# A change to a kernel

A Trainium2 kernel in raw Bass. Each change is traced through the code before it is run; then its result is given, and at the end why.

## The inputs

From the reference program:

~~~python
kernel_name = 'mk_xattn_ffn_d2_seqx_r4_8ca3ec'
~~~

The reference program's inputs, by name, type and shape:

~~~text
x: float32 [64, 128, 256]
ctx_1024: float32 [64, 128, 256]
L0_xattn_Wq: float32 [256, 256]
L0_xattn_bq: float32 [256]
L0_xattn_Wk: float32 [256, 256]
L0_xattn_bk: float32 [256]
L0_xattn_Wv: float32 [256, 256]
L0_xattn_bv: float32 [256]
L0_xattn_Wo: float32 [256, 256]
L0_xattn_bo: float32 [256]
L0_ffn_ln1_w: float32 [256]
L0_ffn_ln1_b: float32 [256]
L0_ffn_ln2_w: float32 [256]
L0_ffn_ln2_b: float32 [256]
L0_ffn_smha_sim: float32 [256, 8]
L0_ffn_smha_gates: float32 [8]
L0_ffn_q_proj: float32 [8, 256, 128]
L0_ffn_k_proj: float32 [8, 256, 128]
L0_ffn_v_proj: float32 [8, 256, 128]
L0_ffn_o_proj: float32 [8, 128, 256]
L0_ffn_moe_sim: float32 [256, 8]
L0_ffn_moe_gates: float32 [8]
L0_ffn_w1: float32 [8, 256, 256]
L0_ffn_w2: float32 [8, 256, 256]
L1_xattn_Wq: float32 [256, 256]
L1_xattn_bq: float32 [256]
L1_xattn_Wk: float32 [256, 256]
L1_xattn_bk: float32 [256]
L1_xattn_Wv: float32 [256, 256]
L1_xattn_bv: float32 [256]
L1_xattn_Wo: float32 [256, 256]
L1_xattn_bo: float32 [256]
L1_ffn_router_w: float32 [8, 256]
L1_ffn_router_b: float32 [8]
L1_ffn_expert_w: float32 [8, 256, 256]
L1_ffn_expert_b: float32 [8, 256]
~~~

## The kernel

This version passes the check below. Parts that the changes do not touch are left out, as marked.

~~~python
from collections import namedtuple
from contextlib import ExitStack
import numpy as np
import concourse.bass as bass
from concourse import mybir
F32 = mybir.dt.float32
F32R = mybir.dt.float32r
BF16 = mybir.dt.bfloat16
U32 = mybir.dt.uint32
I32 = mybir.dt.int32
ALU = mybir.AluOpType
ACT = mybir.ActivationFunctionType
AX = mybir.AxisListType
P = 128
C = 256
KT = C // P
H = 16
D = C // H
E = 8
HID = 128
UH = 4
UNITS = H // UH
LN_EPS = 1e-5
HIDDEN = 1e30
CHUNK = 8
# ... lines 26 to 31 stand in the diff
    return namedtuple("named", values)(*values.values())
def wait(eng, sem, value):
    if isinstance(value, int) and value <= 0:
        return
    eng.wait_ge(sem, value)
def is_(index, value):
    return isinstance(index, int) and index == value
def mm3(pe, out, left, right, first, last):
    pe.matmul(out, left[0], right[0], start=first, stop=False)
    pe.matmul(out, left[1], right[0], start=False, stop=False)
    return pe.matmul(out, left[0], right[1], start=False, stop=last)
class Signals:
    def __init__(self, nc, before=None):
        self.nc, self.before = nc, before
        self.stack, self.all = ExitStack(), []
    def sem(self, name):
        self.all.append(self.stack.enter_context(self.nc.semaphore(name)))
        return self.all[-1]
    def clear_before(self, sp):
        if self.before is not None:
            for sem in self.before.all:
                sp.sem_clear(sem)
# ... lines 54 to 69 stand in the diff
            bits = np.array([rest], np.float32).view(np.uint32) & np.uint32(0xFFFF0000)
            out.append(np.float64(bits.view(np.float32)[0]))
            rest = rest - out[-1]
        return out
    count_q, count_k = np.zeros((P, P)), np.zeros((P, P))
    for j in range(UNITS):
        half, quarter = k % 2 == j // 2, k % 4 == j
        more = 1.5 if j % 2 == j // 2 else 2.0
        for r, (mine, times) in enumerate(((half, 2.0), (quarter, more))):
# ... lines 79 to 96 stand in the diff
        "token": np.arange(N_SEQ)[None, :] * P + k[:, None],
        "tiles": np.tile(np.arange(N_SEQ + E), (P, 1)),
        "rank": np.tile(np.arange(E, 0, -1), (P, 2, 1)),
        "minus_half": np.full((P, 2), -0.5),
        "one": np.ones((P, 1)),
        "euler": np.full((P, 2, E), np.e),
    }
ROWS = [("L0_ffn_smha_gates", E), ("L0_ffn_moe_gates", E), ("L1_ffn_router_b", E)] + [
    (f"{L}_xattn_{n}", C) for L in ("L0", "L1") for n in ("bv", "bo")] + [
    (f"L0_ffn_{n}", C) for n in ("ln1_w", "ln1_b", "ln2_w", "ln2_b")]
FIRST_ROWS = 3 * E + 2 * C
COLUMNS = [(f"{L}_xattn_{n}", 1) for L in ("L0", "L1") for n in ("bq", "bk")] + [
    ("L0_ffn_smha_sim", E), ("L0_ffn_moe_sim", E), ("L1_ffn_router_w", E)]
def layouts(a):
    on_partitions = lambda w: w.reshape(KT, P, -1).transpose(1, 0, 2).reshape(P, -1)
    def score_order(w):
        return w.reshape(-1, UNITS, 2, 2, D).transpose(0, 2, 1, 3, 4).reshape(w.shape)
    def value_order(w):
        return w.reshape(-1, 2, 2, UH, D).transpose(0, 2, 1, 3, 4).reshape(w.shape)
    def output_order(w):
        return w.reshape(KT, 2, UH, D, C).transpose(0, 2, 1, 3, 4).reshape(C, C)
    def attention_weights(wq, wk, wv, wo):
        return np.concatenate([on_partitions(w) for w in (score_order(wq), score_order(wk), value_order(wv),
                                                          output_order(wo))], 1)
    a = dict(a)
    for L in ("L0", "L1"):
        for n in ("bq", "bk"):
            a[f"{L}_xattn_{n}"] = score_order(a[f"{L}_xattn_{n}"])
        a[f"{L}_xattn_bv"] = value_order(a[f"{L}_xattn_bv"])
    n_seq = a["ctx_1024"].shape[0]
    ctx = a["ctx_1024"].reshape(n_seq // 2, 2, P, KT, P).transpose(0, 4, 3, 1, 2).reshape(n_seq // 2, P, KT * 2 * P)
    L0, L1 = ([a[f"{L}_xattn_{n}"] for n in ("Wq", "Wk", "Wv", "Wo")] for L in ("L0", "L1"))
    qkv = np.concatenate([a[f"L0_ffn_{n}_proj"] for n in "qkv"], 2)
    columns = {**a, "L1_ffn_router_w": a["L1_ffn_router_w"].T}
    expert_b = a["L1_ffn_expert_b"].reshape(E * C)
    return {
        "x": a["x"], "ctx": ctx,
        "constants": np.concatenate([c.reshape(P, -1).astype(np.float32) for c in constants().values()], 1),
        "rows": np.concatenate([a[n] for n, _ in ROWS]),
        "columns": np.concatenate([on_partitions(columns[n]) for n, _ in COLUMNS], 1),
        "expert_b": expert_b,
        "weights0": attention_weights(*(w.T for w in L0)),
        "weights1": np.concatenate([on_partitions(w) for w in qkv] + [w for w in a["L0_ffn_o_proj"]], 1),
        "weights2": np.concatenate([on_partitions(w) for n in ("w1", "w2") for w in a[f"L0_ffn_{n}"]], 1),
        "weights3": attention_weights(*L1),
        "weights4": np.concatenate([on_partitions(w.T) for w in a["L1_ffn_expert_w"]], 1),
    }
def busy(pe, S, bank, count):
    for _ in range(count):
        pe.matmul(S.bank[bank], S.before16, S.before16.unsqueeze(1).broadcast_to([P, 4, P]), start=True, stop=True)
class Norm:
    def __init__(self, dve, step):
        self.dve, self.step, self.done = dve, step, 0
    def then(self, ins):
        self.done += 1
        ins.then_inc(self.step, 1)
        self.dve.wait_ge(self.step, self.done)
MEAN_STEPS, VAR_STEPS, SECOND_STEPS = 4, 7, 12
def mean_steps(chain, S, at):
# ... lines 156 to 181 left out
GROUP = 4
# ... lines 183 to 189 left out
    xT_ps = [S.bank[n].rearrange("p (k t) -> p k t", k=KT) for n in (0, 1)]
    dotsT_ps = [S.bank[n][0:E, 0:2 * P] for n in (6, 3)]
    dots_ps = [S.bank[n][:, 0:2 * GROUP * E].rearrange("p (s e) -> p s e", s=2 * GROUP) for n in (2, 7)]
    return xT_ps, dotsT_ps, dots_ps, S.bank[2][:, 0:E]
def sum_columns(pe, S, R, X):
    pe.wait_ge(X.ones_ready, 1)
    for k in range(KT):
        last = pe.matmul(route_banks(S)[3], X.ones[:], R.raw[:, k, :], start=k == 0, stop=k == KT - 1)
    last.then_inc(X.sums_made, 1)
def turn_x(pe, S, X, p):
    wait(pe, X.xT_kept, p - 1)
    for k in range(KT):
        for s in range(2):
            last = pe.transpose(route_banks(S)[0][p % 2][:, k, s * P:(s + 1) * P], S.x[:, 2 * p + s, k * P:(k + 1) * P],
                                S.ident[:])
    last.then_inc(X.xT_made, 1)
def dot_router(pe, S, R, X, p):
    pe.wait_ge(X.xT_kept, p + 1)
    wait(pe, X.dotsT_kept, p - 1)
    for k in range(KT):
        last = pe.matmul(route_banks(S)[1][p % 2], R.raw[:, k, :], X.xT[:, p % 2, k, :], start=k == 0, stop=k == KT - 1)
    last.then_inc(X.dotsT_made, 1)
def turn_dots(pe, S, X, p):
    pe.wait_ge(X.dotsT_kept, p + 1)
    if p < GROUP:
        pe.wait_ge(X.sums_kept, 1)
    for s in range(2):
        last = pe.transpose(route_banks(S)[2][p // GROUP % 2][:, 2 * (p % GROUP) + s, :],
                            X.dotsT[:, p % 2, s * P:(s + 1) * P], S.ident[0:E, 0:E])
    last.then_inc(X.dots_made, 1)
def keep_x(act, S, X, p):
    act.wait_ge(X.xT_made, p + 1)
    wait(act, X.dotsT_made, p - 1)
    act.activation(X.xT[:, p % 2], route_banks(S)[0][p % 2], ACT.Copy).then_inc(X.xT_kept, 1)
def keep_dots(act, S, X, p):
    act.wait_ge(X.dotsT_made, p + 1)
    wait(act, X.dots_made, p - 1)
    act.activation(X.dotsT[:, p % 2], route_banks(S)[1][p % 2], ACT.Copy).then_inc(X.dotsT_kept, 1)
def keep_sums(dve, S, X):
    dve.wait_ge(X.sums_made, 1)
    dve.tensor_copy(X.column_sums[:], route_banks(S)[3]).then_inc(X.sums_kept, 1)
    dve.wait_ge(X.sums_kept, 1)
def describe(dve, S, X, at):
    dve.scalar_tensor_tensor(S.rows[:, at, C], S.mean[:, at], -1.0, S.rstd[:, at], ALU.mult, ALU.mult).then_inc(X.meta, 1)
    dve.tensor_copy(S.rows[:, at, C + 1], S.rstd[:, at]).then_inc(X.meta, 1)
    dve.tensor_copy(S.rows[:, at, C + 3].bitcast(U32), S.token[:, at]).then_inc(X.meta, 1)
def offsets(dve, S, R, X, g):
    size = [P, 2 * GROUP, E]
    shift = S.rows[:, 2 * GROUP * g:2 * GROUP * (g + 1), C].unsqueeze(2).broadcast_to(size)
    over = lambda t: t.unsqueeze(1).broadcast_to(size)
    dve.wait_ge(X.meta, 3 if g < S.n_seq // (2 * GROUP) - 1 else 6)
    dve.tensor_tensor(X.offset[:], over(X.column_sums[:]), shift, ALU.mult).then_inc(X.offset_step, 1)
    dve.wait_ge(X.offset_step, 2 * g + 1)
    dve.tensor_tensor(X.offset[:], X.offset[:], over(R.bias[:]), ALU.add).then_inc(X.offset_step, 1)
    dve.wait_ge(X.offset_step, 2 * g + 2)
def attention(nc, S, L, ctx_dram, W, bias, counted, load_next, signals, first, next_norms, next_table, x_dram=None, R=None, X=None):
    NP = S.n_seq // 2
    early, late = slice(0, S.n_seq - 4), slice(S.n_seq - 2, S.n_seq)
# ... lines 248 to 254 stand in the diff
        sem = lambda name: signals.sem(f"{L}_{name}")
        normed = sb("normed", [P, 2, C])
        ctx_in = sb("ctx_in", [P, 2, KT * 2 * P])
        nT = [sb("nT_hi", [P, KT, 2 * P], F32R), sb("nT_lo", [P, KT, 2 * P], F32R)]
        cT = [sb("cT_hi", [P, 2, KT, 2 * P], F32R), sb("cT_lo", [P, 2, KT, 2 * P], F32R)]
        q_sb = sb("q", [P, KT, 2 * P])
        q_half = sb("q_half", [P, 2, KT, 2 * P])
        kT = sb("kT", [P, 2, KT, 2 * P])
        v_pad = sb("v_pad", [P, 2, 2, 2, 2 * UH, 32])
        probs = sb("probs", [P, UNITS, UH, P])
        probsT = sb("probsT", [P, UNITS, UH, P])
        neg_max = sb("neg_max", [P, UNITS, UH])
        sums, recip = sb("sums", [P, 2, KT, UH, 2]), sb("recip", [P, 2, KT, UH * 2])
        recip_wide = sb("recip_wide", [P, 2, KT, UH * 2 * D])
        o_raw, o_sb = sb("o_raw", [P, 2, 2, KT * P]), sb("o", [P, KT * P])
        oT = [sb("oT_hi", [P, 2, KT, P], F32R), sb("oT_lo", [P, 2, KT, P], F32R)]
        score_bank = [S.bank[u].rearrange("p (h k) -> p h k", h=UH) for u in range(UNITS)]
        pT_ps = [S.bank[n].rearrange("p (h k) -> p h k", h=UH) for n in (4, 0, 4, 4)]
        o_ps = S.bank[5].rearrange("p (z m q) -> p z m q", z=2, m=KT)
        nT_ps, k_ps = (S.bank[6].rearrange("p (k t) -> p k t", k=KT) for _ in range(2))
        v_ps = S.bank[6].rearrange("p (s c) -> p s c", s=2)
        q_ps = S.bank[7].rearrange("p (k t) -> p k t", k=KT)
        y_ps = S.bank[7].rearrange("p (s c) -> p s c", s=2)
        ctx_loaded = [sem("ctx_even_loaded"), sem("ctx_odd_loaded")]
        n_ready, bo_added, x_done = sem("n_ready"), sem("bo_added"), sem("x_done")
        tn_ready, nhi_ready, nlo_ready = sem("tn_ready"), sem("nhi_ready"), sem("nlo_ready")
        chi_ready, clo_ready = sem("chi_ready"), sem("clo_ready")
        q_made, k_made, v_made, y_made = sem("q_made"), sem("k_made"), sem("v_made"), sem("y_made")
        q_ready, kT_ready, v_ready, v_cleared = sem("q_ready"), sem("kT_ready"), sem("v_ready"), sem("v_cleared")
        halves_ready = sem("halves_ready")
        scores_ready, max_ready, exp_done = sem("scores_ready"), sem("max_ready"), sem("exp_done")
        pT_made, pT_ready, pv_done, o_kept = sem("pT_made"), sem("pT_ready"), sem("pv_done"), sem("o_kept")
        recip_done, recip_spread, recip_turned = sem("recip_done"), sem("recip_spread"), sem("recip_turned")
        o_done, o_ready, stats_done = sem("o_done"), sem("o_ready"), sem("stats_done")
        whi_ready, wlo_ready = sem("whi_ready"), sem("wlo_ready")
        late_step, late_root, late_ready = sem("late_step"), sem("late_root"), sem("late_ready")
        next_step, next_root = sem("next_step"), sem("next_root")
        pieces = attention_pieces(S, W)
        BY_ORDER = (1, 2, 0, 3)
        more = lambda p, ahead: not any(is_(p, NP - 1 - d) for d in range(ahead))
        def pairs(eng, step, unrolled=False):
            if unrolled:
                for p in range(NP):
                    step(p, p % 2)
                return
            for p in range(HEAD):
                step(p, p % 2)
            if NP > HEAD + 4:
                with eng.Fori(HEAD // 2, NP // 2 - 2) as i:
                    for b in range(2):
                        step(2 * i + b, b)
            for p in range(NP - 4, NP):
                step(p, p % 2)
        with nc.Block() as block:
            @block.sync
            def _(sp):
                def load(p, b):
                    wait(sp, clo_ready, p - 1)
# ... lines 313 to 321 left out
                    load_x(sp, S, x_dram, 4)
                    load_x(sp, S, x_dram, 5)
                    load(3, 1)
                    load_x(sp, S, x_dram, 6)
                    load_x(sp, S, x_dram, 7)
                    S.load_rows(sp)
                wait(sp, wlo_ready, len(pieces))
                next_loaded = load_next(sp)
                if NP > 4:
                    with sp.Fori(2 if first else 1, NP // 2 - 1) as i:
                        for b in range(2):
                            load(2 * i + b, b)
                for b in range(2):
                    load(NP - 2 + b, b)
                if first:
                    sp.wait_ge(S.rows_loaded, 16)
                wait(sp, *next_loaded)
            @block.tensor
            def _(pe):
                def turn_n(p):
                    wait(pe, n_ready, p + 1)
                    wait(pe, v_ready, p)
                    for k in range(KT):
                        for s in range(2):
                            last = pe.transpose(nT_ps[:, k, s * P:(s + 1) * P],
                                                normed[:, s, k * P:(k + 1) * P], S.ident[:])
                    last.then_inc(tn_ready, 1)
                def project_k(p, b):
                    pe.wait_ge(clo_ready, p + 1)
                    pe.wait_ge(nlo_ready, p + 1)
                    for m in range(KT):
                        for k in range(KT):
                            last = mm3(pe, k_ps[:, m, :], [w[:, 1, k, m * P:(m + 1) * P] for w in (W.hi, W.lo)],
                                       [t[:, b, k, :] for t in cT], k == 0, k == KT - 1)
                    last.then_inc(k_made, 1)
                def project_v(p, b):
                    pe.wait_ge(kT_ready, p + 1)
                    for s in range(2):
                        for k in range(KT):
                            last = mm3(pe, v_ps[:, s, :], [t[:, b, k, s * P:(s + 1) * P] for t in cT],
                                       [w[:, 2, k, :] for w in (W.hi, W.lo)], k == 0, k == KT - 1)
                    last.then_inc(v_made, 1)
                def project_q(p, m):
                    if m == 0:
                        pe.wait_ge(nlo_ready, p + 1)
                        wait(pe, x_done, p - 2)
                    for k in range(KT):
                        last = mm3(pe, q_ps[:, m, :], [w[:, 0, k, m * P:(m + 1) * P] for w in (W.hi, W.lo)],
                                   [t[:, k, :] for t in nT], k == 0, k == KT - 1)
                    last.then_inc(q_made, 1)
                def project_o(p, s):
                    if s == 0:
                        pe.wait_ge(o_ready, 2 * p + 2)
                        if is_(p, NP - 1) or is_(p, NP - 2):
                            pe.wait_ge(x_done, p)
                        else:
                            pe.wait_ge(q_ready, p + 3)
                    for k in range(KT):
                        last = mm3(pe, y_ps[:, s, :], [t[:, s, k, :] for t in oT],
# ... lines 381 to 395 stand in the diff
                    for i in range(UH):
                        m, e = divmod(i, 2)
                        for u in range(UNITS):
                            at = slice(32 * u, 32 * u + 32)
                            last = pe.matmul(score_bank[u][:, i, :], q_half[at, e, m, s * P:(s + 1) * P],
                                             kT[at, b, m, s * P:(s + 1) * P], start=False, stop=True,
                                             skip_group_check=True)
                    last.then_inc(scores_ready, 1)
                def turn_p(p, k):
                    wait(pe, exp_done, UP * p + k + 1)
                    if k % UNITS != 1:
                        wait(pe, pT_ready, UP * p + k - (k % UNITS == 2))
                    for i in range(UH):
                        last = pe.transpose(pT_ps[k % UNITS][:, i, :], probs[:, k % UNITS, i, :], S.ident[:])
                    last.then_inc(pT_made, 1)
                def times_v(p, b, k):
                    s, u = divmod(k, UNITS)
                    m, e = divmod(u, 2)
                    wait(pe, pT_ready, UP * p + k + 1)
                    if u == 0:
                        wait(pe, o_kept, 2 * p + s)
                    if k == 0:
                        pe.wait_ge(v_ready, p + 1)
                    for i in range(UH):
                        last = pe.matmul(o_ps[32 * i:32 * (i + 1), 0, m, :], v_pad[:, b, s, e, UH * m + i, :],
                                         probsT[:, u, i, :], start=u == 0, stop=True, skip_group_check=True)
                    last.then_inc(pv_done, 1)
                def turn_recip(p, s):
                    pe.wait_ge(recip_spread, 2 * p + s + 1)
                    for m in range(KT):
                        last = pe.transpose(o_ps[:, 1, m, :], recip_wide[:, s, m, :], S.ident[:])
                    last.then_inc(recip_turned, 1)
                def step(p, b):
                    for s in range(2):
                        before = (p, b, UNITS) if s else (p - 1, 1 - b, UP)
                        exists = s == 1 or not is_(p, 0)
                        score(p, b, s)
                        if exists:
                            turn_p(before[0], before[2] - 1)
                        if s == 0 and more(p, 1):
                            project_v(p + 1, 1 - b)
                        if s == 1 and more(p, 2):
                            project_k(p + 2, b)
                        if exists:
                            for u in range(UNITS, 0, -1):
                                times_v(before[0], before[1], before[2] - u)
                        turn_p(p, UNITS * s)
                        if exists:
                            turn_recip(before[0], before[2] // UNITS - 1)
                        for half in range(2):
                            if s == 0 and more(p, 1):
                                project_q(p + 1, half)
                            if s == 1 and not is_(p, 0):
                                project_o(p - 1, half)
                        turn_p(p, UNITS * s + 1)
                        turn_p(p, UNITS * s + 2)
                        if s == 0 and more(p, 2):
                            turn_n(p + 2)
                turn_n(0)
# ... lines 455 to 464 left out
                pairs(pe, step)
                turn_p(NP - 1, UP - 1)
# ... lines 467 to 469 left out
                for u in range(UNITS, 0, -1):
                    times_v(NP - 1, 1, UP - u)
# ... lines 472 to 489 left out
            def _(act):
# ... lines 491 to 518 left out
                def exps(p, k):
                    s, u = divmod(k, UNITS)
                    act.wait_ge(max_ready, UP * p + k + 1)
                    wait(act, pT_made, UP * p + k - UNITS + 1)
                    if u == 0:
                        wait(act, recip_done, 2 * p + s - 1)
                    for i in range(UH):
                        last = act.activation(probs[:, k % UNITS, i, :], score_bank[u][:, i, :], ACT.Exp,
                                              bias=neg_max[:, u, i:i + 1], scale=-1.0,
                                              accum_out=sums[:, s, u // 2, i, u % 2:u % 2 + 1])
                    last.then_inc(exp_done, 1)
# ... lines 530 to 567 left out
                pairs(act, step, True)
# ... lines 569 to 584 left out
            def _(dve):
# ... lines 586 to 588 left out
                def keep_v(p, b):
                    dve.wait_ge(v_made, p + 1)
                    wait(dve, pv_done, UP * (p - 1))
                    for e in range(2):
                        half = slice(e * P, (e + 1) * P)
# ... lines 594 to 599 left out
                def row_max(p, k):
                    dve.wait_ge(scores_ready, 2 * p + k // UNITS + 1)
                    u = k % UNITS
                    dve.tensor_reduce(neg_max[:, u, :], score_bank[u], AX.X, ALU.min).then_inc(max_ready, 1)
                def keep_p(p, k):
                    dve.wait_ge(pT_made, UP * p + k + 1)
                    wait(dve, pv_done, UP * p + k - UNITS + 1)
                    dve.tensor_copy(probsT[:, k % UNITS], pT_ps[k % UNITS]).then_inc(pT_ready, 1)
                def invert(p, s):
                    dve.wait_ge(exp_done, UP * p + (s + 1) * UNITS)
                    wait(dve, recip_spread, 2 * p + s - 1)
                    dve.reciprocal(recip[:, s], sums[:, s].rearrange("p m h e -> p m (h e)")).then_inc(recip_done, 1)
                def keep_o(p, s):
                    n = 2 * p + s
                    dve.wait_ge(pv_done, UP * p + (s + 1) * UNITS)
# ... lines 615 to 628 left out
                def step(p, b):
                    for s in range(2):
                        before = (p, 0) if s else (p - 1, 1)
                        exists = s == 1 or not is_(p, 0)
                        row_max(p, UNITS * s)
                        if exists:
                            keep_p(before[0], UNITS * before[1] + UNITS - 1)
# ... lines 636 to 638 left out
                        if exists:
                            keep_o(*before)
# ... lines 641 to 706 left out
                pairs(dve, step, True)
                chain = Norm(dve, next_step)
                keep_p(NP - 1, UP - 1)
# ... lines 710 to 734 left out
            def _(pool):
# ... lines 736 to 739 left out
                def split_q(p):
# ... lines 741 to 743 left out
                    for e in range(2):
                        last = pool.tensor_tensor(q_half[:, e].rearrange("p k t -> p (k t)"), flat,
                                                  S.head_half[:, e:e + 1].broadcast_to([P, KT * 2 * P]), ALU.mult)
# ... lines 747 to 753 left out
                def spread(p, s):
                    pool.wait_ge(recip_done, 2 * p + s + 1)
                    wait(pool, recip_turned, 2 * p + s - 1)
                    narrow = recip[:, s].rearrange("p m g -> p (m g)").unsqueeze(2).broadcast_to([P, KT * 2 * UH, D])
                    pool.tensor_tensor(recip_wide[:, s].rearrange("p m (g d) -> p (m g) d", d=D), narrow,
                                       S.one.unsqueeze(2).broadcast_to([P, KT * 2 * UH, D]), ALU.mult).then_inc(recip_spread, 1)
# ... lines 760 to 784 left out
                def root(at, n):
                    pool.wait_ge(late_step, VAR_STEPS * n)
                    pool.tensor_tensor(S.rstd[:, at], S.var[:, at], S.minus_half[:, 0:1].broadcast_to([P, at.stop - at.start]),
# ... lines 788 to 795 left out
                pairs(pool, step, True)
# ... lines 797 to 801 left out
def normalize_gate(dve, chain, G):
# ... lines 803 to 805 left out
    then(dve.tensor_tensor(G.sim[:], G.sim[:], G.norm[:].unsqueeze(1).broadcast_to([P, KT, E]), ALU.mult))
# ... lines 807 to 858 left out
def gate_after(dve, T, out, exp_done, step, index, ready):
# ... lines 860 to 866 left out
    dve.wait_ge(exp_done, index + 1)
# ... lines 868 to 873 left out
def parities(eng, count, step, ahead=2, begin=0, unrolled=False):
    if unrolled:
        for n in range(begin, count):
            step(n, n % 2)
        return
    for n in range(begin, ahead):
# ... lines 880 to 886 left out
def mixture_attention(nc, S, L, W, G, ln_w, ln_b, next_ln, hs_dram, load_next, signals):
    NS = S.n_seq
    late, early = slice(NS - 4, NS), slice(0, NS - 2)
    Q3 = 3 * HID
    ORDER = (3, 0, 1, 2, 5, 4, 7, 6)
    with ExitStack() as mem:
# ... lines 893 to 919 left out
        names = ("n_made scaled n_ready squared guarded rooted tn_ready nhi_ready nlo_ready first_made first_read "
                 "gate_step gate_exp gate_ready kept q_even_made q_odd_made even_added odd_read odd_added "
                 "turned qkT_ready scored max_ready exp_done recip_done pT_made pT_ready attn_made "
# ... lines 923 to 936 left out
        has = lambda s, ahead: not any(is_(s, NS - 1 - d) for d in range(ahead))
        with nc.Block() as block:
# ... lines 939 to 961 left out
            def _(pe):
# ... lines 963 to 995 left out
                def turn_p(s):
                    pe.wait_ge(M.exp_done, s + 1)
                    wait(pe, M.pT_ready, s)
                    pe.transpose(pT_ps, probs[:], S.ident[:]).then_inc(M.pT_made, 1)
                def times_v(s, b):
                    pe.wait_ge(M.pT_ready, s + 1)
# ... lines 1002 to 1056 left out
            def _(act):
# ... lines 1058 to 1093 left out
                def exps(s):
# ... lines 1095 to 1097 left out
                    act.activation(probs[:], masked[:], ACT.Exp, bias=neg_max[:], scale=-1.0, accum_out=row_sum[:]).then_inc(M.exp_done, 1)
                def keep_p(s):
                    act.wait_ge(M.pT_made, s + 1)
                    wait(act, M.attn_made, s)
                    act.activation(probsT[:], pT_ps, ACT.Copy).then_inc(M.pT_ready, 1)
# ... lines 1103 to 1185 left out
            def _(dve):
# ... lines 1187 to 1193 left out
                def gate_first(s):
                    dve.wait_ge(M.first_made, s + 1)
                    dve.wait_ge(M.rooted, s + 1)
                    gate_before(S, dve, T, G, dots_ps.unsqueeze(1), M.gate_step, s)
# ... lines 1198 to 1214 left out
                def row_max(s):
                    dve.wait_ge(M.scored, s + 1)
                    wait(dve, M.exp_done, s)
                    dve.memset(S.carrier[:, 0:1], 0.0)
                    dve.tensor_tensor_reduce(masked[:], scores, S.hidden[:], 1.0, LARGEST, ALU.add, ALU.min, neg_max[:]
                                             ).then_inc(M.max_ready, 1)
                def sum_scale(s):
                    dve.wait_ge(M.exp_done, s + 1)
# ... lines 1223 to 1290 left out
                def affine_next():
                    w, b = (t[:].unsqueeze(1).broadcast_to([P, 2, C]) for t in next_ln)
# ... lines 1293 to 1350 left out
            def _(pool):
# ... lines 1352 to 1383 left out
                def step(s, b):
# ... lines 1385 to 1399 left out
                    halves = S.minus_half[:, 0:1].broadcast_to([P, 4])
# ... lines 1401 to 1426 left out
def mixture_mlp(nc, S, L, W, G, ln_w, ln_b, hs_dram, load_next, signals):
    NS = S.n_seq
    NP = NS // 2
    late = slice(NS - 2, NS)
    early = slice(0, NS - 2)
    with ExitStack() as mem:
# ... lines 1433 to 1464 left out
        has = lambda p, ahead: not any(is_(p, NP - 1 - d) for d in range(ahead))
        with nc.Block() as block:
            @block.sync
            def _(sp):
# ... lines 1469 to 1479 left out
                parities(sp, NP, step, 4, begin=4)
                wait(sp, *next_loaded)
            @block.tensor
            def _(pe):
# ... lines 1484 to 1504 left out
                def up(p, b, e):
# ... lines 1506 to 1523 left out
                def step(p, b):
                    for e in range(E):
# ... lines 1526 to 1529 left out
                        up(p, b, e)
# ... lines 1531 to 1710 left out
            def _(pool):
# ... lines 1712 to 1718 left out
                def affine(p):
                    pool.wait_ge(M.n_made, p)
                    wide = lambda t: t[:].unsqueeze(1).broadcast_to([P, 2, C])
# ... lines 1722 to 1743 left out
def routed_experts(nc, S, L, W, R, X, bias_dram, out_dram, signals):
    NP = S.n_seq // 2
    early, late = slice(0, S.n_seq - 4), slice(S.n_seq - 4, S.n_seq)
# ... lines 1747 to 1754 left out
    with ExitStack() as mem:
# ... lines 1756 to 1785 left out
        names = ("set bias_loaded bias_rounded bias_split whi_ready wlo_ready shifted logit_step gate_step logits_ready exp_done "
# ... lines 1787 to 1792 left out
        with nc.Block() as block:
# ... lines 1794 to 1815 left out
            def _(pe):
                def places(g):
# ... lines 1818 to 1820 left out
                    pe.matmul(flat(place_ps[g % 2]), S.before16, flat(chosen[:, g]), start=True, stop=True)
                    for s in range(GS - 1):
                        rest = GS - 1 - s
                        last = pe.matmul(place_ps[g % 2][:, s + 1:, :], X.ones16[:],
                                         chosen[:, g, s, :].unsqueeze(1).broadcast_to([P, rest, E]),
                                         start=False, stop=True, skip_group_check=True)
                    if g:
                        pe.wait_ge(M.so_far_ready, g)
                        last = pe.matmul(place_ps[g % 2], X.ones16[:],
                                         so_far16[:, g - 1, :].unsqueeze(1).broadcast_to([P, GS, E]),
                                         start=False, stop=True, skip_group_check=True)
# ... lines 1832 to 1880 left out
            def _(act):
# ... lines 1882 to 1884 left out
                for p in range(GROUP, NP):
# ... lines 1886 to 1888 left out
                    if p == GROUP + 1 or p > 2 * GROUP and p % GROUP == 2:
                        act.wait_ge(M.logits_ready, p // GROUP)
                        act.activation(exp[:], logit[:], ACT.Exp).then_inc(M.exp_done, 1)
# ... lines 1892 to 1894 left out
                act.activation(exp[:], logit[:], ACT.Exp).then_inc(M.exp_done, 1)
# ... lines 1896 to 1916 left out
            def _(dve):
                tt = dve.tensor_tensor
                wide = lambda t: t[:].unsqueeze(2).broadcast_to([P, GS, E])
                over = lambda t: t.unsqueeze(1).broadcast_to([P, GS, E])
# ... lines 1921 to 1927 left out
                def choose(g):
                    at = slice(GS * g, GS * (g + 1))
                    by_token = lambda t: t.unsqueeze(2).broadcast_to([P, GS, E])
# ... lines 1931 to 1950 left out
                def weigh(g):
                    then = chain(M.weighed, 3 * g)
                    dve.wait_ge(M.exp_done, g + 1)
                    then(dve.tensor_reduce(total[:], exp[:], AX.X, ALU.add))
                    then(dve.reciprocal(weight[:, g, :], total[:]))
                    then(dve.tensor_copy(S.rows[:, GS * g:GS * (g + 1), C + 2], weight[:, g, :]))
# ... lines 1957 to 1963 left out
                def table():
                    then = chain(M.table_step, 0)
                    c0, c1, c2, c3 = (sums[:, n, :] for n in range(4))
                    new = slice(E, 2 * E)
                    dve.wait_ge(M.count_made, 1)
                    then(dve.tensor_copy(count[:], count_ps[0:1, :]))
                    then(tt(many[:], count[:].unsqueeze(2).broadcast_to([1, E, TOKENS // P]),
                            S.token[0:1, :].unsqueeze(1).broadcast_to([1, E, TOKENS // P]), ALU.is_gt))
# ... lines 1972 to 1975 left out
                    by_tile = lambda t: t.unsqueeze(1).broadcast_to([1, TILES, E])
                    then(tt(passed[:], S.tiles[0:1, :].unsqueeze(2).broadcast_to([1, TILES, E]), by_tile(c3[:, new]), ALU.is_ge))
# ... lines 1978 to 2000 left out
                def split_bias():
                    dve.wait_ge(M.bias_loaded, 16)
                    dve.scalar_tensor_tensor(minus_two[:], S.ident[:, 0:1].broadcast_to([P, P]), -1.0,
                                             S.ident[:, 1:2].broadcast_to([P, P]), ALU.mult, ALU.subtract).then_inc(M.bias_rounded, 1)
# ... lines 2005 to 2039 left out
            def _(pool):
                pool.wait_ge(late_step, VAR_STEPS)
                pool.tensor_tensor(S.rstd[:, late], S.var[:, late], S.minus_half[:, 0:1].broadcast_to([P, 4]), ALU.pow
                                   ).then_inc(late_root, 1)
                pool.wait_ge(X.meta, 3)
                for s in range(S.n_seq):
# ... lines 2046 to 2050 left out
                    pool.indirect_dma_start(sorted_rows, bass.IndirectOffsetOnAxis(slots[:, s:s + 1], 0),
                                            S.rows[:, s, :], None).then_inc(M.scattered_most if s == S.n_seq - 5 else M.scattered, 16)
# ... lines 2053 to 2058 left out
def load_x(dma, S, a, n):
    at = slice(n * CHUNK, (n + 1) * CHUNK)
    dma.dma_start(S.x[:, at, :], a["x"][at].rearrange("s t c -> t s c")).then_inc(S.x_loaded[n], 16)
def x_stats(dve, S, n, begin, count):
    dve.wait_ge(S.x_loaded[n], 16)
    for s in range(n * CHUNK + begin, n * CHUNK + begin + count):
        last = dve.bn_stats(S.stats[:, s, :], S.x[:, s, :])
    last.then_inc(S.x_measured, 1)
def setup(nc, S, a, gates, R):
    loaded, columns_loaded, gates_loaded = S.sem("setup_loaded"), S.sem("columns_loaded"), S.sem("gates_loaded")
    S.weights_loaded, S.rows_loaded = S.sem("weights0_loaded"), S.sem("rows_loaded")
    S.x_loaded = [S.sem(f"x{n}_loaded") for n in range(S.n_seq // CHUNK)]
    S.x_measured = S.sem("x_measured")
    first = slice(0, CHUNK)
    step, worked, squared, made, rooted = (S.sem(f"setup_{n}") for n in ("step", "worked", "squared", "made", "rooted"))
    chunk_step, chunk_root, gate_step = S.sem("chunk_step"), S.sem("chunk_root"), S.sem("gates_step")
    rows = lambda begin, end: (S.row_tile[:, begin:end], a["rows"][begin:end].partition_broadcast(P))
    S.load_rows = lambda dma: dma.dma_start(*rows(FIRST_ROWS, sum(w for _, w in ROWS))).then_inc(S.rows_loaded, 16)
# ... lines 2077 to 2084 left out
    S.finish_gates = finish_gates
    with nc.sbuf_tensor("setup_ones", [P, P], F32) as ones, nc.Block() as block:
        @block.sync
        def _(sp):
            sp.dma_start(S.columns[:], a["columns"]).then_inc(columns_loaded, 16)
            sp.dma_start(*rows(0, 3 * E)).then_inc(gates_loaded, 16)
# ... lines 2091 to 2095 left out
        def _(act):
            act.dma_start(S.raw[:, 0:4 * KT * C], a["weights0"]).then_inc(S.weights_loaded, 16)
            act.dma_start(*rows(3 * E, FIRST_ROWS)).then_inc(loaded, 16)
            for n, G in enumerate(gates):
                act.wait_ge(step, 2 * n + 2)
                act.activation(G.norm[:], G.norm[:], ACT.Sqrt).then_inc(rooted, 1)
            act.wait_ge(gates_loaded, 16)
            for G in gates:
                act.activation(G.gates[:], G.gates[:], ACT.Exp, scale=-1.0).then_inc(rooted, 1)
        @block.tensor
        def _(pe):
            for n, G in enumerate(gates):
                pe.wait_ge(worked, n + 2)
                pe.matmul(S.bank[n][:, 0:KT * E], ones[:], G.work[:].rearrange("p k e -> p (k e)"),
                          start=True, stop=True).then_inc(squared, 1)
        @block.vector
        def _(dve):
            chain, chunk = Norm(dve, step), Norm(dve, chunk_step)
            dve.memset(ones[:], 1.0).then_inc(worked, 1)
            dve.wait_ge(columns_loaded, 16)
            for G in gates:
                dve.tensor_tensor(G.work[:], G.sim[:], G.sim[:], ALU.mult).then_inc(worked, 1)
            for n, G in enumerate(gates):
                measure_gate(dve, chain, G, S.bank[n], squared, n)
            for begin in (0, 4):
                x_stats(dve, S, 0, begin, 4)
            dve.wait_ge(S.x_measured, 2)
            mean_steps(chunk, S, first)
            var_steps(chunk, S, first)
            dve.wait_ge(chunk_root, 1)
            shift_by(dve, S, first, S.shift, S.rstd)
        @block.gpsimd
        def _(pool):
            pool.wait_ge(loaded, 2 * 16)
            pool.wait_ge(chunk_step, VAR_STEPS)
            pool.tensor_tensor(S.rstd[:, first], S.var[:, first], S.minus_half[:, 0:1].broadcast_to([P, CHUNK]), ALU.pow
                               ).then_inc(chunk_root, 1)
def program(nc, a, out):
    with ExitStack() as mem:
        def sb(name, shape, dt=F32):
            return mem.enter_context(nc.sbuf_tensor(name, shape, dt))
        S = Named()
        S.n_seq = a["x"].shape[0]
        S.sem = lambda name: mem.enter_context(nc.semaphore(name))
        S.bank = [mem.enter_context(nc.psum_tensor(f"bank{n}", [P, 512], F32))[:] for n in range(8)]
        S.rows = sb("x_all", [P, S.n_seq, ROW])
        S.x = S.rows[:, :, 0:C]
        S.stats = sb("stats", [P, S.n_seq, 6])
        S.mean, S.var, S.root = (sb(n, [P, S.n_seq]) for n in ("mean", "var", "root"))
        S.rstd, S.rstd2 = sb("rstd", [P, S.n_seq]), sb("rstd2", [P, S.n_seq])
        S.shift, S.shift2 = S.var, S.root
        S.raw = sb("raw_weights", [P, 2 * E * KT * C])
        S.ffn_normed = sb("ffn_normed", [P, 2, C])
        S.carrier, S.warm = sb("carrier", [P, 2]), sb("warm", [P, 1])
        def parts(tile, widths):
            ends = np.cumsum(widths)
            return [tile[:, int(e) - w:int(e)] for e, w in zip(ends, widths)]
        shapes = {n: c.shape[1:] for n, c in constants().items()}
        widths = [int(np.prod(s)) for s in shapes.values()]
        S.constants = sb("constants", [P, sum(widths)])
# ... lines 2156 to 2163 stand in the diff
        row = dict(zip([n for n, _ in ROWS], parts(S.row_tile, [w for _, w in ROWS])))
        S.columns = sb("columns", [P, KT * sum(w for _, w in COLUMNS)])
        column = dict(zip([n for n, _ in COLUMNS], parts(S.columns, [KT * w for _, w in COLUMNS])))
        by_expert = lambda name: column[name].rearrange("p (k e) -> p k e", k=KT)
        def gate(name, split):
            return named(sim=by_expert(f"{name}_sim"), work=sb(f"{name}_work", [P, KT, E]), norm=sb(f"{name}_norm", [P, E]),
                         split=sb(f"{name}_split", [P, KT, 2 * E], F32R)[:] if split else None, gates=row[f"{name}_gates"])
        B = {L: named(q=column[f"{L}_bq"], k=column[f"{L}_bk"], v=row[f"{L}_bv"], o=row[f"{L}_bo"])
             for L in ("L0_xattn", "L1_xattn")}
        ln1, ln2 = ((row[f"L0_ffn_{n}_w"], row[f"L0_ffn_{n}_b"]) for n in ("ln1", "ln2"))
        attention_gate, mlp_gate = gate("L0_ffn_smha", False), gate("L0_ffn_moe", True)
        R = named(raw=by_expert("L1_ffn_router_w"), split=sb("router_split", [P, KT, 2 * E], F32R)[:],
                  bias=row["L1_ffn_router_b"])
        hs_dram = nc.dram_tensor("hs", a["x"].shape, F32).ap()
        def weights(own, name, shape):
            return [own.enter_context(nc.sbuf_tensor(f"{name}_{part}", shape, F32R)) for part in ("hi", "lo")]
        weights_loaded = [S.sem(f"weights{n}_loaded") for n in range(1, 5)]
        def load_weights(n):
            def start(dma):
                source = a[f"weights{n}"]
                dma.dma_start(S.raw[:, 0:source.shape[1]], source).then_inc(weights_loaded[n - 1], 16)
                return weights_loaded[n - 1], 16
            return start
        setup(nc, S, a, (attention_gate, mlp_gate), R)
        with ExitStack() as own:
            W = Named()
            W.hi, W.lo = weights(own, "W0", [P, 4, KT, C])
            signals = Signals(nc)
            attention(nc, S, "L0", a["ctx"], W, B["L0_xattn"], True, load_weights(1), signals, True, 2, ACT.Exp, a)
        with ExitStack() as own:
            W = Named()
            Q3 = 3 * HID
            flat = weights(own, "W1", [P, E * KT * Q3 + KT * E])
            ends = np.cumsum([KT * (Q3 + (E if e == 1 else 0)) for e in range(E)])
            W.hi, W.lo = ([t[:, int(end) - KT * width:int(end)].rearrange("p (k w) -> p k w", k=KT)
                           for end, width in zip(ends, [Q3 + (E if e == 1 else 0) for e in range(E)])] for t in flat)
            W.o_hi, W.o_lo = weights(own, "W1_o", [P, E, C])
            raw = S.raw[:, 0:E * KT * 3 * HID].rearrange("p (e k w) -> p e k w", e=E, k=KT)
            raw_o = S.raw[:, E * KT * 3 * HID:].rearrange("p (e c) -> p e c", e=E)
            gate_columns = [t[1][:, :, Q3:] for t in (W.hi, W.lo)]
            W.pieces = ([(*gate_columns, attention_gate.sim)]
                        + [(W.hi[e][:, :, 0:Q3], W.lo[e][:, :, 0:Q3], raw[:, e]) for e in (1, 3, 0, 2, 5, 4, 7, 6)]
                        + [(W.o_hi[:, e:e + 4], W.o_lo[:, e:e + 4], raw_o[:, e:e + 4]) for e in (0, 4)])
            before, signals = signals, Signals(nc, signals)
            mixture_attention(nc, S, "M1", W, attention_gate, *ln1, ln2, hs_dram, load_weights(2), signals)
            before.stack.close()
        with ExitStack() as own:
            W = Named()
            W.hi, W.lo = weights(own, "W2", [P, 2, E, KT, C])
            raw = S.raw[:].rearrange("p (w e k c) -> p w e k c", w=2, e=E, k=KT)
            W.pieces = [(W.hi[:, w, e], W.lo[:, w, e], raw[:, w, e]) for e in range(E) for w in range(2)]
            before, signals = signals, Signals(nc, signals)
            mixture_mlp(nc, S, "M2", W, mlp_gate, *ln2, hs_dram, load_weights(3), signals)
            before.stack.close()
        X = routing(nc, mem, S.sem)
        with ExitStack() as own:
            W = Named()
            W.hi, W.lo = weights(own, "W3", [P, 4, KT, C])
            before, signals = signals, Signals(nc, signals)
            attention(nc, S, "L1", a["ctx"], W, B["L1_xattn"], False, load_weights(4), signals, False, 1, ACT.Exp, R=R, X=X)
            before.stack.close()
        with ExitStack() as own:
# ... lines 2226 to 2228 left out
            before, signals = signals, Signals(nc, signals)
            routed_experts(nc, S, "M4", W, R, X, a["expert_b"], out, signals)
            before.stack.close()
            signals.stack.close()
def kernel(**inputs):
# ... lines 2234 to 2237 left out
    for name, value in layouts({n: np.asarray(v) for n, v in inputs.items()}).items():
        value = np.ascontiguousarray(value)
# ... lines 2240 to 2244 left out
~~~

## The check

Each version is built for the chip and then run in the instruction-level simulator with its race detector on. The run must end, and the outputs must be finite and agree with the reference within bounds. A version can fail by a data race, a semaphore race, a deadlock, NaN or inf, wrong values, a read of memory that it has not written, or a refusal by the build. The simulator fills memory that was never written with NaN and refuses most reads of bytes that still belong to an earlier tile.

## Change 1, to the kernel above

~~~diff
--- before.py
+++ after.py
@@ -26,6 +26,8 @@
 ROW = C + 4
 N_SEQ = 64
 LARGEST = 3e38
+FULL_GROUPS = 32 - 6
+LATE = 3 * FULL_GROUPS
 class Named:
     pass
 def named(**values):
@@ -54,16 +56,14 @@
 def constants():
     k = np.arange(P)
     causal = k[:, None] <= k[None, :]
-    pairs, triples = 2 * 32 - 6 - 12, 12
-    of_three = (2.0 ** np.array([75, 24, -27]), np.array([0.0, 2.0 ** -51, 1.0]), 2.0 ** 51)
-    of_two = (2.0 ** np.array([63, -20]), np.array([0.0, 2.0 ** -20]), 2.0 ** 63)
-    hide_q, hide_k, begin = np.zeros((2, P, P)), np.zeros((2, P, P)), 0
-    for n, (rows, keys, later) in enumerate([of_three] * triples + [of_two] * pairs):
-        end = begin + len(rows)
+    rows, keys, later = 2.0 ** np.array([75, 24, -27]), np.array([0.0, 2.0 ** -51, 1.0]), 2.0 ** 51
+    hide_q, hide_k = np.zeros((2, P, P)), np.zeros((2, P, P))
+    for n, begin in enumerate(range(0, P, 3)):
+        end = min(begin + 3, P)
         for u in range(UNITS):
-            at = (n // 32, 32 * u + (n if n < 32 else n - 32 + 6))
-            hide_q[at][begin:end], hide_k[at][begin:end], hide_k[at][end:] = rows, keys, later
-        begin = end
+            at = (0, 32 * u + 6 + n) if n < FULL_GROUPS else (1, 32 * u + n - FULL_GROUPS)
+            hide_q[at][begin:end], hide_k[at][begin:end] = rows[:end - begin], keys[:end - begin]
+            hide_k[at][end:] = later
     def thirds(v):
         out, rest = [], np.float64(v)
         for _ in range(3):
@@ -79,18 +79,17 @@
             for n, part in enumerate(thirds(-np.log(times))):
                 count_q[32 * j + 3 * r + n] = mine
                 count_k[32 * j + 3 * r + n] = mine * part
-    counted = (k % 32 < 6)[:, None]
     def packed(v):
         bits = v.astype(np.float32).view(np.uint32) >> np.uint32(16)
         return np.ascontiguousarray(bits.astype(np.uint16)).view(np.float32)
     return {
         "ident": np.eye(P),
         "hidden": np.where(causal.T, 0.0, HIDDEN),
-        "hide_q": packed(hide_q[0]),
-        "hide_k": packed(hide_k[0]),
-        "rest_q": packed(np.where(counted, count_q, hide_q[1])),
-        "rest_k": packed(hide_k[1]),
-        "rest_count_k": packed(np.where(counted, count_k, hide_k[1])),
+        "mask_q": packed(hide_q[0] + count_q),
+        "mask_k": packed(hide_k[0]),
+        "mask_count_k": packed(hide_k[0] + count_k),
+        "late_q": packed(hide_q[1]),
+        "late_k": packed(hide_k[1]),
         "head_half": (k[:, None] // D % 2 == np.arange(2)[None, :]) * -D ** -0.5,
         "before": packed(1.0 * (k[:, None] < k[None, :])),
         "region": np.tile(np.arange(E) * (N_SEQ * P + P), (P, 1)),
@@ -248,7 +247,7 @@
     HEAD = 10 if first else 2
     second, third = slice(CHUNK, 3 * CHUNK), slice(3 * CHUNK, S.n_seq)
     UP = 2 * UNITS
-    rest_k16 = S.rest_count_k16 if counted else S.rest_k16
+    mask_k16 = S.mask_count_k16 if counted else S.mask_k16
     with ExitStack() as mem:
         def sb(name, shape, dt=F32):
             return mem.enter_context(nc.sbuf_tensor(f"{L}_{name}", shape, dt))
@@ -381,15 +380,18 @@
                                    [w[:, 3, k, :] for w in (W.hi, W.lo)], k == 0, k == KT - 1)
                     last.then_inc(y_made, 1)
                 def score(p, b, s):
-                    for q16, k16, start in ((S.hide_q16, S.hide_k16, True), (S.rest_q16, rest_k16, False)):
-                        for u in range(UNITS):
-                            at = slice(32 * u, 32 * u + 32)
-                            if start:
-                                wait(pe, exp_done, UP * p + UNITS * (s - 1) + u + 1)
-                            if start and u == 0:
-                                wait(pe, pT_ready, UP * p + UNITS * (s - 1) + 2)
-                            pe.matmul(score_bank[u], q16[at, :], k16[at, :].unsqueeze(1).broadcast_to([32, UH, P]),
-                                      start=start, stop=True, skip_group_check=not start)
+                    for u in range(UNITS):
+                        at = slice(32 * u, 32 * u + 32)
+                        wait(pe, exp_done, UP * p + UNITS * (s - 1) + u + 1)
+                        if u == 0:
+                            wait(pe, pT_ready, UP * p + UNITS * (s - 1) + 2)
+                        pe.matmul(score_bank[u], S.mask_q16[at, :], mask_k16[at, :].unsqueeze(1).broadcast_to([32, UH, P]),
+                                  start=True, stop=True)
+                    for u in range(UNITS):
+                        at = slice(32 * u, 32 * u + 32)
+                        pe.matmul(score_bank[u][:, :, LATE:], S.late_q16[at, :],
+                                  S.late_k16[at, LATE:].unsqueeze(1).broadcast_to([32, UH, P - LATE]),
+                                  start=False, stop=True, skip_group_check=True)
                     if s == 0:
                         pe.wait_ge(halves_ready, p + 1)
                         pe.wait_ge(kT_ready, p + 1)
@@ -2156,8 +2158,8 @@
         c = dict(zip(shapes, parts(S.constants, widths)))
         S.ident, S.hidden, S.head_half, S.minus_half = c["ident"], c["hidden"], c["head_half"], c["minus_half"]
         S.one = c["one"]
-        S.hide_q16, S.hide_k16, S.rest_q16, S.rest_k16, S.rest_count_k16, S.before16 = (
-            c[n].bitcast(BF16) for n in ("hide_q", "hide_k", "rest_q", "rest_k", "rest_count_k", "before"))
+        S.mask_q16, S.mask_k16, S.mask_count_k16, S.late_q16, S.late_k16, S.before16 = (
+            c[n].bitcast(BF16) for n in ("mask_q", "mask_k", "mask_count_k", "late_q", "late_k", "before"))
         S.region, S.token, S.tiles = c["region"], c["token"], c["tiles"]
         S.rank, S.euler = (c[n].rearrange("p (s e) -> p s e", e=E) for n in ("rank", "euler"))
         S.row_tile = sb("rows", [P, sum(w for _, w in ROWS)])
~~~

### Trace

1. The hunks in order.
 - Constants: adds `FULL_GROUPS = 26` and `LATE = 78`.
 - `constants()`, hiding rows: replaces 12 triples and 46 pairs with triples only. Groups below 26 go to plane 0 at row `32*u + 6 + n`, the rest to plane 1 at row `32*u + n - 26`.
 - `constants()`, result: five packed tables, `mask_q`, `mask_k`, `mask_count_k`, `late_q` and `late_k`, replace five others. The count rows move into the first pair.
 - `attention`: `mask_k16` replaces `rest_k16`.
 - `score`: one full-bank matmul per unit with `start=True`, then one matmul per unit on columns 78 to 127 with `start=False`. It touches banks 0 to 3 and waits on `exp_done` and `pT_ready`.
 - `program`: the names bound to the constant slices change.

2. Group layout. `range(0, P, 3)` gives begin = 0, 3, ..., 126, so n runs 0 to 42, which is 43 groups. Group 0 sits at plane 0, row 6. Group 25 (begin 75, end 78) sits at row 31, still inside the 32-row block. Group 26 (begin 78) sits at plane 1, row 0, and group 42 at row 16. No row is used twice and none leaves its unit's block. 3 * 26 = 78, so `LATE` is exactly where group 26 begins.

3. Mask values. Query begin+0 has row 2^75. Against its keys it gives 0, 2^24 and 2^75, and against later keys 2^75 * 2^51 = 2^126. Query begin+1 (2^24) gives 0, 2^-27, 2^24, then 2^75. Query begin+2 (2^-27) gives 0, 2^-78, 2^-27, then 2^24. Visible keys therefore get at most 2^-27 and hidden keys at least 2^24. The largest value, 2^126, is below the fp32 maximum. Each query is nonzero in only one group, so no two large products add up. A hidden term gives an exponent near -2^24 or far below it and the exponential is 0. The values are powers of two, so `packed`, which keeps the upper 16 bits, loses nothing.

4. The last group is short: does its slicing match? begin = 126, end = min(129, 128) = 128. `rows[:2]` and `keys[:2]` fill two places each. Query 126 against key 127 gives 2^75 * 2^-51 = 2^24, hidden. Query 127 against key 127 gives 2^-27, visible. `hide_k[at][128:]` is empty. The shapes agree and the causal edge is right.

5. Could the count rows collide with the hiding rows now that `hide_q[0] + count_q` is a sum? The count writes go to `32 * j + 3 * r + n` with r in 0, 1 and n in 0..2, which are rows 0 to 5 of each block. Plane 0 uses rows 6 to 31, so the sum only joins disjoint rows. Plane 1 reuses rows 0 to 5 but lies in other tables, and `late_q` never meets `mask_count_k`. In the uncounted layer `mask_q` still carries the count rows, but `mask_k` is zero in rows 0 to 5, so they add zero. No overlap exists.

6. Does the narrower second matmul miss anything? For plane 1, `hide_k` is nonzero only from key begin >= 78, so columns 0 to 77 are zero there. For queries 0 to 77, keys from 78 on are hidden by `later` in plane 0, which the full-width first matmul covers. A query such as 100 has its group in plane 1 (n = 33). Plane 0 gives it zero everywhere, and plane 1 gives 2^24 at key 101, the last of its group, and 2^75 from key 102 on. The union is the full causal mask.

7. Operand shapes. `score_bank[u][:, :, LATE:]` is [128, 4, 50] inside one 2 KiB bank, with dim 0 the partitions. The moving operand `S.late_k16[at, LATE:]` broadcasts to [32, 4, 50], 200 columns, and its slice begins 156 bytes into the table, a multiple of the bf16 size. The stationary operand is [32, 128] on the same 32 partitions. Both are bf16 in SBUF and the output is fp32 PSUM, legal for TensorE.

8. Accumulation bits. The PSUM page of the Trainium skill says that a `first_mm` matmul clears the bits of the whole bank on the quadrants it writes and sets those of its own outputs, and that a later write adds where the bit is set. The first matmul writes all 512 columns of bank u over 128 partitions, so every bit is set. The late matmul then adds on its 200 columns, and the q·k matmuls add on all columns. Columns 0 to 77 of each head keep the first matmul's value, as intended. `stop=True` ends nothing on the hardware, and both the late and the score matmuls carry `skip_group_check=True`.

9. Were waits lost when the two-pass loop was split? Formerly `exp_done` was awaited under `start` for each u, and `pT_ready` under `start and u == 0`. Both are now in the first loop, unconditional for each u and under `u == 0`. For p = 0, s = 0, u = 0 they are 8*0 - 4 + 1 = -3 and -2, and `wait` skips them as non-positive ints. For p = 0, s = 1 they are `exp_done` >= 1, 2, 3, 4 and `pT_ready` >= 2. For p = 5, s = 0, u = 3 it is 40 - 4 + 4 = 40, all exps of pair 4. For p = 31, s = 1, u = 3 it is 248 + 4 = 252. `pT_ready` >= 2 of the preceding four covers `pT_ps[1]`, which is bank 0. No bank is overwritten before its readers finish.

10. Could the late pass clash across row tiles? The PSUM page of the Trainium skill warns that different row tiles must not write one bank at once. Bank u is written only from partitions 32u to 32u+31 in all three passes of `score`. Consecutive writes of one bank come from the same row tile, and the TensorE page says matmuls start and complete in program order. The reader `row_max` is held by `scores_ready`, incremented on the last q·k matmul after both mask passes. That closes it.

11. Who writes the new tables? `constants()` returns them, `layouts` concatenates whatever it returns, and `program` takes shapes and widths from the same dict and slices by name. Five tables of 64 words replace five of 64 words, so the total width and the later offsets are the same. All six names in the tuple exist in the dict. The lines that load the constants are left out, but they move a tile whose size does not change.

12. Forecast. The riskiest access is the late matmul adding to a partial column range. It is covered by the full-bank `start=True` matmul on the same bank and row tile, and `LATE` coincides with the first key of group 26, the first group in plane 1. No fault was found, so the version should pass.

Verdict before the run: it passes the check (chance of passing: 95 in 100).

### Result

The version passed the check. It also gave the right result on a Trainium2 chip.

## Why change 1 passed

A near version produced NaN or inf:

~~~text
NonfiniteError: unnamed has 3172 nonfinite elements, 19.3603515625%
~~~

From that version to this one (the hunks that bear on the fault; one other is left out):

~~~diff
--- before.py
+++ after.py
@@ -27,4 +27,6 @@
 N_SEQ = 64
 LARGEST = 3e38
+FULL_GROUPS = 32 - 6
+LATE = 3 * FULL_GROUPS
 class Named:
     pass
@@ -55,14 +57,12 @@
     k = np.arange(P)
     causal = k[:, None] <= k[None, :]
-    size, apart, hidden = 5, 51, 24
-    starts = [n * size if n < 24 else 24 * size + (n - 24) * (size - 1) for n in range(26)] + [P]
-    hide_q, hide_k = np.zeros((P, P)), np.zeros((P, P))
-    for n, (begin, end) in enumerate(zip(starts, starts[1:])):
-        up = apart * np.arange(end - begin - 1, -1, -1)
+    rows, keys, later = 2.0 ** np.array([75, 24, -27]), np.array([0.0, 2.0 ** -51, 1.0]), 2.0 ** 51
+    hide_q, hide_k = np.zeros((2, P, P)), np.zeros((2, P, P))
+    for n, begin in enumerate(range(0, P, 3)):
+        end = min(begin + 3, P)
         for u in range(UNITS):
-            at = 32 * u + 6 + n
-            hide_q[at, begin:end] = 2.0 ** (hidden - 127.0 + up)
-            hide_k[at, begin + 1:end] = 2.0 ** (127.0 - apart - up[1:])
-            hide_k[at, end:] = 2.0 ** 127
+            at = (0, 32 * u + 6 + n) if n < FULL_GROUPS else (1, 32 * u + n - FULL_GROUPS)
+            hide_q[at][begin:end], hide_k[at][begin:end] = rows[:end - begin], keys[:end - begin]
+            hide_k[at][end:] = later
     def thirds(v):
         out, rest = [], np.float64(v)
@@ -86,7 +86,9 @@
         "ident": np.eye(P),
         "hidden": np.where(causal.T, 0.0, HIDDEN),
-        "mask_q": packed(hide_q + count_q),
-        "mask_k": packed(hide_k),
-        "mask_count_k": packed(hide_k + count_k),
+        "mask_q": packed(hide_q[0] + count_q),
+        "mask_k": packed(hide_k[0]),
+        "mask_count_k": packed(hide_k[0] + count_k),
+        "late_q": packed(hide_q[1]),
+        "late_k": packed(hide_k[1]),
         "head_half": (k[:, None] // D % 2 == np.arange(2)[None, :]) * -D ** -0.5,
         "before": packed(1.0 * (k[:, None] < k[None, :])),
@@ -386,4 +388,9 @@
                         pe.matmul(score_bank[u], S.mask_q16[at, :], mask_k16[at, :].unsqueeze(1).broadcast_to([32, UH, P]),
                                   start=True, stop=True)
+                    for u in range(UNITS):
+                        at = slice(32 * u, 32 * u + 32)
+                        pe.matmul(score_bank[u][:, :, LATE:], S.late_q16[at, :],
+                                  S.late_k16[at, LATE:].unsqueeze(1).broadcast_to([32, UH, P - LATE]),
+                                  start=False, stop=True, skip_group_check=True)
                     if s == 0:
                         pe.wait_ge(halves_ready, p + 1)
~~~

The easiest break was fp32 range. In the passing version `rows, keys, later = 2.0 ** np.array([75, 24, -27]), np.array([0.0, 2.0 ** -51, 1.0]), 2.0 ** 51` caps every mask product at 2^75 * 2^51 = 2^126, below the fp32 maximum, while hidden keys still get at least 2^24.

The near version packed groups of five (the last two of four) into 26 rows. Its first query had 2^(24-127+204) = 2^101 and its later keys 2^127, giving 2^228; its second query gave 2^50 * 2^127 = 2^177.

Counting the pairs above fp32 range: each of the 24 groups of five has one in-group pair (2^177) and two queries against 128 - 5(n+1) later keys, in all 24 + 2 * (3072 - 1500) = 3168. Group 24 adds its first query against 4 keys: 3172. The message gives 3172 and 19.3603515625%, which is 3172 of 16384 = 128 * 128, one head's score block; the message does not name the reading instruction.

Triples need 43 groups, more than the 26 free rows per unit, hence the second matmul on columns from `LATE` = 78. The rule is fp32 range, applied to constants in the code; the message's count confirms it.

The trace in hindsight. The forecast was right. Step 3 decided it: it formed the products with the later keys, 2^126, 2^75 and 2^24, and set the largest against the fp32 maximum, which is the limit the near version crossed. Steps 2, 4 and 6 recount correctly: 43 groups, group 26 beginning at 78, a last group of two, and full coverage with the late columns.

Step 11 rests partly on left-out lines, those that load the constants, and says so. The passing run settles for the simulator, and the chip run for the chip, that the partial-column accumulation of step 8 and the moved waits of step 9 give right results.

To carry over. When a mask is built from products of powers of two, add the exponents of the largest row and the largest key, later keys included, and compare with fp32 range. When groups are shrunk to fit, recount the rows and check that the extra matmul starts at the first key it must cover.
